# Earlier, per-batch placement of the delta-t chain in the static schedule of a fused Mamba-mixer and FFN kernel

A Trainium2 kernel in raw Bass, reviewed for correctness before it was run.

## The reference

~~~python
import numpy as np
import jax
import jax.numpy as jnp
def _softmax(x, axis=-1):
    return jax.nn.softmax(x, axis=axis)
def _gelu(x):
    return jax.nn.gelu(x, approximate=True)
def _silu(x):
    return jax.nn.silu(x)
def _sigmoid(x):
    return jax.nn.sigmoid(x)
def _layernorm(x, axis=-1, eps=1e-05):
    m = jnp.mean(x, axis=axis, keepdims=True)
    v = jnp.var(x, axis=axis, keepdims=True)
    return (x - m) / jnp.sqrt(v + eps)
def _scatter_add(tgt, idx, src, axis=0):
    return tgt.at[idx].add(src)
def _segment_sum(src, seg, n):
    return jax.ops.segment_sum(src, seg, n)
kernel_name = 'mk_xattn_ffn_d1_seqx_r8_b7a7e5'
def setup_inputs(seed: int=0):
    np.random.seed(seed)
    _w = jnp.asarray
    def _rec_inputs():
        import jax
        import jax.numpy as jnp
        _rk = jax.random.key(seed)
        x = 2.818e-05 + 1 * jax.random.normal(jax.random.fold_in(_rk, 1), (4, 256, 256), jnp.float32)
        _lenS = 256 - jax.random.randint(jax.random.fold_in(_rk, 7), (4,), 0, max(1, 256 // 4) + 1, jnp.int32)
        _lenS2 = 256 - jax.random.randint(jax.random.fold_in(_rk, 8), (4,), 0, max(1, 256 // 4) + 1, jnp.int32)
        _ctx_1024P = jax.random.normal(jax.random.fold_in(_rk, 11), (4, 16, 128), jnp.float32)
        _ctx_1024c = jax.random.dirichlet(jax.random.fold_in(_rk, 511), 0.3 * jnp.ones((16,), jnp.float32), (4, 256))
        _ctx_1024t = jnp.einsum('bsk,bkd->bsd', _ctx_1024c, _ctx_1024P)
        _ctx_1024t = _ctx_1024t * jax.lax.rsqrt(jnp.mean(jnp.square(_ctx_1024t)) + 1e-12) * 0.953939
        ctx_1024 = 7.22013e-05 + 1.00017 * (_ctx_1024t + 0.3 * jax.random.normal(jax.random.fold_in(_rk, 611), (4, 256, 128), jnp.float32))
        return (x, ctx_1024)
    x, ctx_1024 = _rec_inputs()
    def _L0_xattn_setup():
        import jax, jax.numpy as jnp
        import numpy as np
        B_, L_, D_MODEL = (4, 256, 128)
        D_STATE, D_CONV, EXPAND = (16, 4, 2)
        D_INNER = EXPAND * D_MODEL
        DT_RANK = (D_MODEL + 15) // 16
        def silu(x):
            return x * jax.nn.sigmoid(x)
        key = jax.random.key(seed)
        ks = jax.random.split(key, 10)
        f32 = jnp.float32
        hidden_states = jax.random.normal(ks[0], (B_, L_, D_MODEL), dtype=f32)
        z = jax.random.normal(ks[1], (B_, D_INNER, L_), dtype=f32)
        in_proj_w = jax.random.normal(ks[2], (D_INNER, D_MODEL), dtype=f32) * 0.02
        conv_w = jax.random.normal(ks[3], (D_INNER, 1, D_CONV), dtype=f32) * 0.1
        conv_b = jax.random.normal(ks[4], (D_INNER,), dtype=f32) * 0.02
        x_proj_w = jax.random.normal(ks[5], (DT_RANK + 2 * D_STATE, D_INNER), dtype=f32) * 0.02
        dt_proj_w = jax.random.uniform(ks[6], (D_INNER, DT_RANK), dtype=f32, minval=-DT_RANK ** (-0.5), maxval=DT_RANK ** (-0.5))
        dt = jnp.exp(jax.random.uniform(ks[7], (D_INNER,), dtype=f32, minval=np.log(0.001), maxval=np.log(0.1)))
        dt_proj_b = jnp.log(jnp.expm1(dt))
        A_log = jnp.log(jnp.broadcast_to(jnp.arange(1, D_STATE + 1, dtype=f32), (D_INNER, D_STATE)))
        D = jnp.ones((D_INNER,), f32)
        return {'hidden_states': hidden_states, 'z': z, 'in_proj_w': in_proj_w, 'conv_w': conv_w, 'conv_b': conv_b, 'x_proj_w': x_proj_w, 'dt_proj_w': dt_proj_w, 'dt_proj_b': dt_proj_b, 'A_log': A_log, 'D': D}
    _L0_xattn_all = _L0_xattn_setup()
    _L0_xattn_in = {k: v for k, v in _L0_xattn_all.items() if k in ('in_proj_w', 'conv_w', 'conv_b', 'x_proj_w', 'dt_proj_w', 'dt_proj_b', 'A_log', 'D')}
    del _L0_xattn_all
    def _L0_ffn_setup():
        import jax, jax.numpy as jnp
        import numpy as np
        EPS = 1e-05
        def rms_norm(x):
            return x * jax.lax.rsqrt(jnp.mean(x * x, axis=-1, keepdims=True) + EPS)
        def act_quant(x):
            scale = 127.0 / jnp.clip(jnp.max(jnp.abs(x), axis=-1, keepdims=True), 1e-05)
            q = jnp.clip(jnp.round(x * scale), -128.0, 127.0) / scale
            return x + jax.lax.stop_gradient(q - x)
        def weight_quant(w):
            scale = 1.0 / jnp.clip(jnp.mean(jnp.abs(w)), 1e-05)
            q = jnp.clip(jnp.round(w * scale), -1.0, 1.0) / scale
            return w + jax.lax.stop_gradient(q - w)
        def bitlinear158(x, w, b):
            xq = act_quant(rms_norm(x))
            wq = weight_quant(w)
            return jnp.einsum('bsd,od->bso', xq, wq) + b
        def layer_norm(x, g, b):
            mu = jnp.mean(x, axis=-1, keepdims=True)
            var = jnp.mean((x - mu) ** 2, axis=-1, keepdims=True)
            return (x - mu) * jax.lax.rsqrt(var + EPS) * g + b
        key = jax.random.key(seed)
        ks = jax.random.split(key, 3)
        d, inner = (256, 1024)
        x = jax.random.normal(ks[0], (4, 256, d), dtype=jnp.float32)
        w1 = jax.random.normal(ks[1], (inner, d), dtype=jnp.float32) * 0.02
        b1 = jnp.zeros((inner,), jnp.float32)
        ln_g = jnp.ones((inner,), jnp.float32)
        ln_b = jnp.zeros((inner,), jnp.float32)
        w2 = jax.random.normal(ks[2], (d, inner), dtype=jnp.float32) * 0.02
        b2 = jnp.zeros((d,), jnp.float32)
        return {'x': x, 'w1': w1, 'b1': b1, 'ln_g': ln_g, 'ln_b': ln_b, 'w2': w2, 'b2': b2}
    _L0_ffn_all = _L0_ffn_setup()
    _L0_ffn_in = {k: v for k, v in _L0_ffn_all.items() if k in ('w1', 'b1', 'ln_g', 'ln_b', 'w2', 'b2')}
    del _L0_ffn_all
    return {'x': x, 'ctx_1024': ctx_1024, 'L0_xattn_in_proj_w': _L0_xattn_in['in_proj_w'], 'L0_xattn_conv_w': _L0_xattn_in['conv_w'], 'L0_xattn_conv_b': _L0_xattn_in['conv_b'], 'L0_xattn_x_proj_w': _L0_xattn_in['x_proj_w'], 'L0_xattn_dt_proj_w': _L0_xattn_in['dt_proj_w'], 'L0_xattn_dt_proj_b': _L0_xattn_in['dt_proj_b'], 'L0_xattn_A_log': _L0_xattn_in['A_log'], 'L0_xattn_D': _L0_xattn_in['D'], 'L0_ffn_w1': _L0_ffn_in['w1'], 'L0_ffn_b1': _L0_ffn_in['b1'], 'L0_ffn_ln_g': _L0_ffn_in['ln_g'], 'L0_ffn_ln_b': _L0_ffn_in['ln_b'], 'L0_ffn_w2': _L0_ffn_in['w2'], 'L0_ffn_b2': _L0_ffn_in['b2']}
def reference(x, ctx_1024, L0_xattn_in_proj_w, L0_xattn_conv_w, L0_xattn_conv_b, L0_xattn_x_proj_w, L0_xattn_dt_proj_w, L0_xattn_dt_proj_b, L0_xattn_A_log, L0_xattn_D, L0_ffn_w1, L0_ffn_b1, L0_ffn_ln_g, L0_ffn_ln_b, L0_ffn_w2, L0_ffn_b2):
    import jax
    import jax.numpy as jnp
    def _L0_xattn_ref(hidden_states, z, in_proj_w, conv_w, conv_b, x_proj_w, dt_proj_w, dt_proj_b, A_log, D):
        import jax, jax.numpy as jnp
        import numpy as np
        B_, L_, D_MODEL = (4, 256, 128)
        D_STATE, D_CONV, EXPAND = (16, 4, 2)
        D_INNER = EXPAND * D_MODEL
        DT_RANK = (D_MODEL + 15) // 16
        def silu(x):
            return x * jax.nn.sigmoid(x)
        Bsz, L, _ = hidden_states.shape
        d_inner, _, d_conv = conv_w.shape
        dt_rank = dt_proj_w.shape[1]
        d_state = A_log.shape[1]
        x = jnp.einsum('bld,ed->bel', hidden_states, in_proj_w)
        xc = jax.lax.conv_general_dilated(x, conv_w, window_strides=(1,), padding=[(d_conv - 1, 0)], feature_group_count=d_inner, dimension_numbers=('NCH', 'OIH', 'NCH'))
        x = silu(xc + conv_b[None, :, None])
        x_dbl = jnp.einsum('bdl,ed->bel', x, x_proj_w)
        dt_low, Bm, Cm = jnp.split(x_dbl, [dt_rank, dt_rank + d_state], axis=1)
        dt = jnp.einsum('brl,dr->bdl', dt_low, dt_proj_w)
        dt = jax.nn.softplus(dt + dt_proj_b[None, :, None])
        A = -jnp.exp(A_log)
        dt_t = jnp.moveaxis(dt, -1, 0)
        B_t = jnp.moveaxis(Bm, -1, 0)
        C_t = jnp.moveaxis(Cm, -1, 0)
        u_t = jnp.moveaxis(x, -1, 0)
        def step(state, inp):
            d, b, c, u = inp
            dA = jnp.exp(d[..., None] * A)
            state = state * dA + (d * u)[..., None] * b[:, None, :]
            y = jnp.einsum('bdn,bn->bd', state, c)
            return (state, y)
        state0 = jnp.zeros((Bsz, d_inner, d_state), x.dtype)
        _, ys = jax.lax.scan(step, state0, (dt_t, B_t, C_t, u_t))
        y = jnp.moveaxis(ys, 0, 2)
        y = y + D[None, :, None] * x
        y = y * silu(z)
        return jnp.swapaxes(y, 1, 2)
    def _L0_ffn_ref(x, w1, b1, ln_g, ln_b, w2, b2):
        import jax, jax.numpy as jnp
        import numpy as np
        EPS = 1e-05
        def rms_norm(x):
            return x * jax.lax.rsqrt(jnp.mean(x * x, axis=-1, keepdims=True) + EPS)
        def act_quant(x):
            scale = 127.0 / jnp.clip(jnp.max(jnp.abs(x), axis=-1, keepdims=True), 1e-05)
            q = jnp.clip(jnp.round(x * scale), -128.0, 127.0) / scale
            return x + jax.lax.stop_gradient(q - x)
        def weight_quant(w):
            scale = 1.0 / jnp.clip(jnp.mean(jnp.abs(w)), 1e-05)
            q = jnp.clip(jnp.round(w * scale), -1.0, 1.0) / scale
            return w + jax.lax.stop_gradient(q - w)
        def bitlinear158(x, w, b):
            xq = act_quant(rms_norm(x))
            wq = weight_quant(w)
            return jnp.einsum('bsd,od->bso', xq, wq) + b
        def layer_norm(x, g, b):
            mu = jnp.mean(x, axis=-1, keepdims=True)
            var = jnp.mean((x - mu) ** 2, axis=-1, keepdims=True)
            return (x - mu) * jax.lax.rsqrt(var + EPS) * g + b
        h = jax.nn.silu(bitlinear158(x, w1, b1))
        h = jax.nn.gelu(h, approximate=False)
        h = layer_norm(h, ln_g, ln_b)
        return bitlinear158(h, w2, b2)
    x = x + _L0_xattn_ref(ctx_1024, _layernorm(x, axis=-1), L0_xattn_in_proj_w, L0_xattn_conv_w, L0_xattn_conv_b, L0_xattn_x_proj_w, L0_xattn_dt_proj_w, L0_xattn_dt_proj_b, L0_xattn_A_log, L0_xattn_D)
    x = x + _L0_ffn_ref(_layernorm(x, axis=-1), L0_ffn_w1, L0_ffn_b1, L0_ffn_ln_g, L0_ffn_ln_b, L0_ffn_w2, L0_ffn_b2)
    return x
_drawn_inputs = setup_inputs
def setup_inputs(seed=0):
    import zlib
    import numpy as np
    out = dict(_drawn_inputs(seed))
    spreads = {'L0_xattn_D': (1.0, 0.6),
     'L0_ffn_b1': (0.0, 2.0),
     'L0_ffn_ln_g': (1.0, 0.6),
     'L0_ffn_ln_b': (0.0, 2.0),
     'L0_ffn_b2': (0.0, 2.0)}
    factors = {'ctx_1024': 3.434,
     'L0_xattn_in_proj_w': 3.443,
     'L0_xattn_conv_w': 3.546,
     'L0_xattn_conv_b': 5.672,
     'L0_xattn_x_proj_w': 8.0,
     'L0_xattn_dt_proj_w': 8.0,
     'L0_xattn_dt_proj_b': 8.0,
     'L0_xattn_A_log': 8.0,
     'L0_ffn_w1': 8.0,
     'L0_ffn_w2': 7.887}
    for name, (base, spread) in spreads.items():
        noise = np.random.default_rng([zlib.crc32(name.encode()), seed]).standard_normal(out[name].shape)
        drawn = base * np.exp(spread * noise) if base else spread * noise
        out[name] = jnp.asarray(drawn.astype(out[name].dtype))
    for name, factor in factors.items():
        out[name] = (out[name] * factor).astype(out[name].dtype)
    return out
~~~

## The kernel before

This version passed the check below.

Parts that the change does not touch are left out, as marked.

~~~python
from contextlib import ExitStack
import concourse.bass as bass
from concourse import mybir
F32 = mybir.dt.float32
BF16 = mybir.dt.bfloat16
I32 = mybir.dt.int32
ACT = mybir.ActivationFunctionType
ALU = mybir.AluOpType
AX = mybir.AxisListType
P = 128
NB, L, D = 4, 256, 256
DM = 128
NS, R, TAPS = 16, 8, 4
HID = 1024
HALVES = D // P
SG = 4
GROUPS = NS // SG
UPB = HALVES * GROUPS
UNITS = NB * UPB
UW = SG * L
DA_RING, DBU_RING, ST_RING = 6, 2, 6
AHEAD = 3
TPB = L // P
TILES = NB * TPB
KB = HID // P
HSLOTS = 4
EPS = 1e-5
LEVELS = 127.0
ROUND = 12582912.0
SMALL_E = 2.0 ** -8
C_CONV, C_CB, C_DTB, C_D, C_A = 0, TAPS, TAPS + 1, TAPS + 2, TAPS + 3
CH = C_A + NS
XM = 2 * NS + R
STEPS = ("ln1", "root1", "quant1", "turn_q1", "add_b2", "copy_q1", "mm1", "silu", "gelu", "bn2", "root2a", "norm",
         "gain", "shift", "amax2", "square", "root2b", "scales2", "scale2", "quant2", "turn_q2", "copy_q2", "mm2", "res")
LAGS = ((2, 2, 3, 3, 4, 4, 5, 6, 6, 8, 8, 9, 10, 10, 11, 11, 11, 12, 13, 13, 13, 14, 14, 15),
        (2, 2, 3, 3, 4, 4, 5, 6, 6, 8, 8, 9, 10, 10, 11, 11, 11, 12, 13, 13, 13, 14, 14, 15),
        (2, 2, 3, 3, 4, 4, 4, 5, 5, 6, 6, 7, 7, 7, 8, 8, 8, 9, 9, 10, 10, 10, 11, 12),
        (2, 2, 3, 3, 4, 4, 4, 5, 5, 6, 6, 7, 7, 7, 8, 8, 8, 9, 9, 10, 10, 10, 11, 12))
APART = (0, 0, 0, 0, 0, 0, 0, 0, 0, 0, 0, 0, 1, 1, 1, 1, 1, 1, 1, 1, 1, 1, 1, 1)
GATE = (1, 1, 2)
DTLAG = {"xdbl": 0, "copy_xd": 1, "dtraw": 1, "dt_bias": 2, "dt_neg": 3, "dt_exp": 3, "dt_series": 3, "dt_mask": 4,
         "dt_sum": 4}
EARLY = {("z_root", 0): 0, ("silu_u", 1): 0, ("sum_weights", 0): 1, ("sum_weights", 1): 1, ("wsum", 0): 2,
         ("wmean", 0): 3, ("silu_u", 2): 4, ("silu_u", 3): 4, ("silu_z", 0): 4, ("silu_z", 1): 4, ("silu_z", 2): 4,
         ("silu_z", 3): 4, ("scale_weights", 0): 5, ("scale_weights", 1): 6, ("clip_weights", 0): 6,
         ("clip_weights", 1): 7}
VECTOR = ("wmean", "clip_weights", "dt_neg", "dt_mask", "dt_sum", "ln1", "quant1", "bn2", "gain", "amax2", "scales2", "res")
SCALAR = ("silu_u", "sum_weights", "silu_z", "scale_weights", "copy_xd", "dt_bias", "dt_exp", "copy_q1", "silu", "gelu", "norm", "square", "scale2", "copy_q2")
POOL = ("z_root", "dt_series", "root1", "add_b2", "root2a", "shift", "root2b", "quant2")
PER_TILE = ("mm1", "silu", "gelu", "bn2", "root2a", "norm", "gain", "shift", "amax2", "square", "root2b", "scales2",
            "scale2", "quant2", "turn_q2", "copy_q2", "mm2", "res")
def schedule():
    vec, act, pool, pe = {}, {}, {}, {}
    def put(table, at, *work):
        table.setdefault(at, []).append(work)
    def place(step, at, i):
        table = vec if step in VECTOR else act if step in SCALAR else pool if step in POOL else pe
        put(table, at, step, i)
    for b in range(1, NB):
        for step, lag in DTLAG.items():
            place(step, UPB * (b - 1) + lag, b)
    for (step, i), at in EARLY.items():
        place(step, at, i)
    for b in range(NB):
        for h in range(HALVES):
            e = UPB * b + GROUPS * (h + 1)
            put(vec, e + GATE[0], "gate", 2 * b + h)
            put(pe, e + GATE[1], "turn_y", 2 * b + h)
            put(vec, e + GATE[2], "x1", 2 * b + h)
        e = UPB * (b + 1)
        for step, lag, apart in zip(STEPS, LAGS[b], APART):
            if step in PER_TILE:
                for i in range(TPB):
                    place(step, e + lag + i * apart, TPB * b + i)
            else:
                place(step, e + lag, b)
    order = {"gate": -3, "turn_y": -2, "x1": -1}
    for table in (vec, pe):
        for works in table.values():
            works.sort(key=lambda w: order.get(w[0], 0))
    return vec, act, pool, pe, UNITS + max(LAGS[-1]) + 2
def mixer_ffn(nc, x, ctxT, inwT, xprojT, dtpT, chan, taps, w1T, w2T, rows, ident, spread, out):
    vec_at, act_at, pool_at, pe_at, END = schedule()
    with ExitStack() as ctx:
        def sb(name, shape, dt=F32):
            return ctx.enter_context(nc.sbuf_tensor(name, shape, dt))
        def sem(name):
            return ctx.enter_context(nc.semaphore(name))
        x_nat = sb("x_nat", [P, HALVES, NB, D])
        siluz = sb("siluz", [P, HALVES, NB, L])
        ctx_sb = sb("ctx_sb", [P, NB * L])
        inw_sb = sb("inw_sb", [P, D])
        taps_sb = sb("taps_sb", [P, TAPS, D])
        inw_taps = taps_sb
        xproj_sb = sb("xproj_sb", [P, HALVES, XM])
        dtp_sb = sb("dtp_sb", [XM, D])
        chan_sb = sb("chan_sb", [P, HALVES, CH])
        id_f = sb("id_f", [P, P])
        id_b = sb("id_b", [P, P], BF16)
        ones = sb("ones", [P, P])
        cv = sb("cv", [P, HALVES, NB, L])
        u = cv
        dt = sb("dt", [P, HALVES, 2, L])
        dtu = sb("dtu", [P, HALVES, 2, L])
        negA = sb("negA", [P, HALVES, NS])
        xd = sb("xd", [XM, NB, L])
        sp_v, sp_e, sp_ln, sp_mask, sp_ser = (sb(n, [P, HALVES, L]) for n in ("sp_v", "sp_e", "sp_ln", "sp_mask", "sp_ser"))
        bc = sb("bc", [P, GROUPS, 2, SG, L])
        dA = sb("dA", [P, DA_RING, UW])
        dBu = sb("dBu", [P, DBU_RING, UW])
        st = sb("st", [P, ST_RING, UW])
        yg = sb("yg", [P, 2, L])
        w1q = sb("w1q", [P, HALVES, HID], BF16)
        w2q = sb("w2q", [P, KB, D], BF16)
        rows_sb = sb("rows_sb", [P, 3 * HID + D])
        w_raw = sb("w_raw", [P, 2, 2048])
        hid = w_raw[:, :, :].rearrange("p a (b n) -> p (a b) n", b=2)
        xc = sb("xc", [P, TPB, D])
        q1 = sb("q1", [P, TPB, D], BF16)
        q1T = sb("q1T", [P, TPB, HALVES, P], BF16)
        diag = sb("diag", [P, 2, P])
        q2 = sb("q2", [P, 2, HID], BF16)
        q2T = sb("q2T", [P, 2, KB, P], BF16)
        junk = sb("junk", [P, HID], BF16)
        res = sb("res", [P, 2, D])
        stats = sb("stats", [P, 8 + 2 + 4, 6])
        zmv = sb("zmv", [P, HALVES * NB, 2])
        zr = sb("zr", [P, 4, HALVES * NB])
        mv1 = sb("mv1", [P, TPB, 2])
        amax1 = sb("amax1", [P, TPB])
        sm1 = sb("sm1", [P, 8, TPB])
        mv2 = sb("mv2", [P, 2, 2])
        am2 = sb("am2", [P, 2])
        sm2 = sb("sm2", [P, 2, 16])
        wabs = sb("wabs", [P, 2])
        wmean = sb("wmean", [P, 2, 2])
        m_half = sb("m_half", [P, 8])
        ps = ctx.enter_context(nc.psum_tensor("ps", [P, 8 * 512], F32))
        def bank(n, k=1):
            return ps[:, n * 512:(n + k) * 512]
        yacc = bank(0)[:, 0:L]
        head = bank(1)
        mm2, yT = bank(2)[:, 0:D], bank(2)[:, D:2 * D]
        tq = bank(3).bitcast(BF16)
        mm1 = [bank(4, 2), bank(6, 2)]
        xin = [bank(1), bank(7), bank(4), bank(5)]
        in_ctx0, in_ctx, in_inw, in_chan, in_taps, in_x, in_proj, in_dtp, in_id, in_w1, in_w2, in_rows = (
            sem("in_" + n) for n in ("ctx0", "ctx", "inw", "chan", "taps", "x", "proj", "dtp", "id", "w1", "w2", "rows"))
        spread_out = sem("spread_out")
        bc_in = [sem(f"bc_in{g}") for g in range(GROUPS)]
        out_done = [sem("out_done_even"), sem("out_done_odd")]
        consts_set, zeros_set, id_cast = sem("consts_set"), sem("zeros_set"), sem("id_cast")
        z_stats, z_aggr, z_small, z_ready = sem("z_stats"), sem("z_aggr"), sem("z_small"), sem("z_ready")
        expA_done, negA_ready = sem("expA_done"), sem("negA_ready")
        wabs_done, wsum_ready, wmean_step = sem("wabs_done"), sem("wsum_ready"), sem("wmean_step")
        w_scaled, w_clip = sem("w_scaled"), sem("w_clip")
        taps_scaled = sem("taps_scaled")
        xin_ready, conv_step, u_ready = sem("xin_ready"), sem("conv_step"), sem("u_ready")
        xdbl_ready, xd_copied, dtraw_ready = sem("xdbl_ready"), sem("xd_copied"), sem("dtraw_ready")
        dt_v, dt_negd, dt_e, dt_ln = sem("dt_v"), sem("dt_negd"), sem("dt_e"), sem("dt_ln")
        dt_ser, dt_step, dt_cp = sem("dt_ser"), sem("dt_step"), sem("dt_cp")
        dbu_done, exp_done, scanned, prod_done, summed = (
            sem(n) for n in ("dbu_done", "exp_done", "scanned", "prod_done", "summed"))
        gate_step, y_turned, x1_half = sem("gate_step"), sem("y_turned"), sem("x1_half")
        bn1_done, mv1_done, xc_done, amax1_done, root1_step, sc1_step = (
            sem(n) for n in ("bn1_done", "mv1_done", "xc_done", "amax1_done", "root1_step", "sc1_step"))
        q1_scaled, q1_done, q1_turned, q1T_done, b2_added = (
            sem(n) for n in ("q1_scaled", "q1_done", "q1_turned", "q1T_done", "b2_added"))
        diag_done, mm1_done, silu_done, gelu_done, bn2_done, mv2_done, root2a_step, norm_done, gained, shifted = (
            sem(n) for n in ("diag_done", "mm1_done", "silu_done", "gelu_done", "bn2_done", "mv2_done",
                             "root2a_step", "norm_done", "gained", "shifted"))
        amax2_done, sq_done, root2b_step, sc2_step, w_done, q2_done, q2_turned, q2T_done, mm2_done, res_done = (
            sem(n) for n in ("amax2_done", "sq_done", "root2b_step", "sc2_step", "w_done", "q2_done",
                             "q2_turned", "q2T_done", "mm2_done", "res_done"))
        def where(k):
            return k // UPB, k // GROUPS % HALVES, k % GROUPS
        block = ctx.enter_context(nc.Block())
        @block.sync
        def _(sp):
            sp.dma_start(ctx_sb[:, 0:L], ctxT[:, 0:L]).then_inc(in_ctx0, 16)
            sp.dma_start(chan_sb[:, :, :], chan).then_inc(in_chan, 16)
            sp.dma_start(ctx_sb[:, L:NB * L], ctxT[:, L:NB * L]).then_inc(in_ctx, 16)
            for h in range(HALVES):
                sp.dma_start(x_nat[:, h], x[:, h * P:(h + 1) * P, :].rearrange("b p d -> p b d")).then_inc(in_x, 16)
            sp.dma_start(w_raw[:, 0].rearrange("p (k n) -> p k n", k=HALVES),
                         w1T.rearrange("(k p) n -> p k n", p=P)).then_inc(in_w1, 16)
            sp.dma_start(w_raw[:, 1].rearrange("p (k n) -> p k n", k=KB),
                         w2T.rearrange("(k p) n -> p k n", p=P)).then_inc(in_w2, 16)
            def store(t):
                sp.wait_ge(res_done, t + 1)
                sp.dma_start(out[t // TPB, t % TPB * P:(t % TPB + 1) * P, :], res[:, t % 2, :])\
                    .then_inc(out_done[t % 2], 16)
            for b in range(NB):
                sp.wait_ge(xd_copied, b + 1)
                sp.dma_start(spread[b], xd[0:2 * NS, b, :]).then_inc(spread_out, 16)
                sp.wait_ge(spread_out, 16 * (b + 1))
                for g in range(GROUPS):
                    if b:
                        last = UPB * b - GROUPS + g
                        sp.wait_ge(dbu_done, last + 1)
                        sp.wait_ge(prod_done, last + 1)
                    sp.dma_start(bc[:, g].rearrange("p a s l -> p (a s l)"),
                                 spread[b, 2 * SG * g:2 * SG * (g + 1), :].rearrange("s l -> (s l)").partition_broadcast(P))\
                        .then_inc(bc_in[g], 16)
                if b == 0:
                    sp.dma_start(rows_sb[:, :], rows.partition_broadcast(P)).then_inc(in_rows, 16)
            for t in range(TILES):
                store(t)
            for s in out_done:
                sp.wait_ge(s, 16 * TILES // 2)
        @block.tensor
        def _(pe):
            turned, made = [0], [0]
            pe.wait_ge(in_inw, 16)
            pe.wait_ge(in_ctx0, 16)
            for h in range(HALVES):
                mm = nc.tensor.matmul(xin[0][:, h * L:(h + 1) * L], inw_sb[:, h * P:(h + 1) * P], ctx_sb[:, 0:L],
                                      start=True, stop=True)
            mm.then_inc(xin_ready, 1)
            def convolve(b):
                pe.wait_ge(in_ctx, 16)
                pe.wait_ge(taps_scaled, 1)
                for h in range(HALVES):
                    for s in range(TAPS):
                        mm = nc.tensor.matmul(xin[b][:, h * L + s:(h + 1) * L], inw_taps[:, s, h * P:(h + 1) * P],
                                              ctx_sb[:, b * L:(b + 1) * L - s], start=s == 0, stop=s == TAPS - 1)
                mm.then_inc(xin_ready, 1)
            def xdbl(b):
                if b == 0:
                    pe.wait_ge(in_proj, 16)
                else:
                    pe.wait_ge(dt_v, HALVES * b)
                pe.wait_ge(u_ready, b + 1)
                for h in range(HALVES):
                    mm = nc.tensor.matmul(head[0:XM, 0:L], xproj_sb[:, h, :], u[:, h, b, :], start=h == 0, stop=h == 1)
                mm.then_inc(xdbl_ready, 1)
            def dtraw(b):
                if b == 0:
                    pe.wait_ge(in_dtp, 16)
                pe.wait_ge(xd_copied, b + 1)
                for h in range(HALVES):
                    mm = nc.tensor.matmul(head[:, h * L:(h + 1) * L], dtp_sb[2 * NS:XM, h * P:(h + 1) * P],
                                          xd[2 * NS:XM, b, :], start=True, stop=True)
                mm.then_inc(dtraw_ready, 1)
            def sum_states(k):
                b, h, ng = where(k)
                if ng == 0 and k:
                    pe.wait_ge(gate_step, 2 * (k // GROUPS) - 1)
                pe.wait_ge(prod_done, k + 1)
                for i in range(SG):
                    mm = nc.tensor.matmul(yacc, id_f[:, :], st[:, k % ST_RING, i * L:(i + 1) * L],
                                          start=ng == 0 and i == 0, stop=ng == GROUPS - 1 and i == SG - 1)
                mm.then_inc(summed, 1)
            def wsum(_):
                pe.wait_ge(wabs_done, 2)
                pe.wait_ge(consts_set, 1)
                nc.tensor.matmul(bank(6)[:, 0:2], ones[:, :], wabs[:, :], start=True, stop=True).then_inc(wsum_ready, 1)
            def turn_y(g):
                pe.wait_ge(gate_step, 2 * g + 2)
                if g:
# ... lines 262 to 315 left out
            made_q1, made_q2 = [0], [0]
            work = {"wsum": wsum, "xdbl": xdbl, "dtraw": dtraw, "turn_y": turn_y, "turn_q1": turn_q1, "mm1": do_mm1,
                    "turn_q2": turn_q2, "mm2": do_mm2}
            xdbl(0)
            dtraw(0)
            convolve(1)
            convolve(2)
# ... lines 323 to 330 left out
        def _(act):
# ... lines 332 to 336 left out
            def silu_u(b):
# ... lines 338 to 345 left out
                ins.then_inc(u_ready, 1)
            def copy_xd(b):
                act.wait_ge(xdbl_ready, b + 1)
                nc.scalar.activation(xd[:, b, :], head[0:XM, 0:L], ACT.Copy).then_inc(xd_copied, 1)
            def dt_bias(b):
                act.wait_ge(dtraw_ready, b + 1)
                if b:
                    act.wait_ge(dt_step, 3 * b)
                for h in range(HALVES):
                    nc.scalar.activation(sp_v[:, h, :], head[:, h * L:(h + 1) * L], ACT.Identity,
                                         bias=chan_sb[:, h, C_DTB:C_DTB + 1]).then_inc(dt_v, 1)
            def dt_exp(b):
                act.wait_ge(dt_negd, b + 1)
                nc.scalar.activation(sp_e[:, :, :], sp_e[:, :, :], ACT.Exp).then_inc(dt_e, 1)
# ... lines 360 to 425 left out
            def silu_z(b):
                act.wait_ge(z_small, 4)
                for h in range(HALVES):
                    j = h * NB + b
                    nc.scalar.activation(siluz[:, h, b, :], x_nat[:, h, b, :], ACT.Silu,
                                         bias=zr[:, 3, j:j + 1], scale=zr[:, 1, j:j + 1]).then_inc(z_ready, 1)
            work = {"silu_u": silu_u, "silu_z": silu_z, "sum_weights": sum_weights, "copy_xd": copy_xd, "dt_bias": dt_bias, "dt_exp": dt_exp,
                    "scale_weights": scale_weights, "copy_q1": copy_q1, "silu": silu, "gelu": gelu, "norm": norm,
                    "square": square, "scale2": scale2, "copy_q2": copy_q2}
            silu_u(0)
            copy_xd(0)
            nc.scalar.preload_act_table_set("natural_log_exp_and_others")
            act.wait_ge(in_chan, 16)
            nc.scalar.activation(negA[:, :, :], chan_sb[:, :, C_A:CH], ACT.Exp).then_inc(expA_done, 1)
            dt_bias(0)
            dt_exp(0)
            for k in range(AHEAD):
                exps(k)
# ... lines 444 to 449 left out
        def _(pool):
# ... lines 451 to 456 left out
            def z_root(_):
# ... lines 458 to 465 left out
                ts(zr[:, 3, :], zr[:, 2, :], -1.0, None, ALU.mult).then_inc(z_small, 1)
            def dt_series(b):
                pool.wait_ge(dt_e, b + 1)
                if b:
# ... lines 470 to 516 left out
            def quant2(t):
# ... lines 518 to 522 left out
                ts(q2[:, t % 2, :], hid[:, t % HSLOTS], 1.0, -ROUND, ALU.mult, ALU.add).then_inc(q2_done, 1)
            work = {"z_root": z_root, "dt_series": dt_series, "root1": root1, "add_b2": add_b2, "root2a": root2a, "shift": shift,
                    "root2b": root2b, "quant2": quant2}
            for k in range(END):
# ... lines 527 to 531 left out
        def _(dve):
            ts, tt, stt = nc.vector.tensor_scalar, nc.vector.tensor_tensor, nc.vector.scalar_tensor_tensor
            def conv(b):
                n = 0
                dve.wait_ge(xin_ready, b + 1)
                for s in range(TAPS):
                    for h in range(HALVES):
# ... lines 539 to 546 left out
                        ins.then_inc(conv_step, 1)
            def dt_neg(b):
                dve.wait_ge(dt_v, HALVES * (b + 1))
                if b:
                    dve.wait_ge(dt_step, 3 * b)
                stt(out=sp_e[:, :, :], in0=sp_v[:, :, :], scalar=-1.0, in1=sp_v[:, :, :], op0=ALU.mult,
                    op1=ALU.min).then_inc(dt_negd, 1)
            def dt_mask(b):
                dve.wait_ge(dt_e, b + 1)
                ts(sp_mask[:, :, :], sp_e[:, :, :], SMALL_E, None, ALU.is_lt).then_inc(dt_step, 1)
                if b == 0:
                    ts(sp_ser[:, :, :], sp_e[:, :, :], -0.5, 1.0, ALU.mult, ALU.add).then_inc(dt_ser, 1)
                    dve.wait_ge(dt_ser, 1)
                    tt(sp_ser[:, :, :], sp_ser[:, :, :], sp_e[:, :, :], ALU.mult).then_inc(dt_ser, 1)
            def dt_sum(b):
                dve.wait_ge(dt_step, 3 * b + 1)
                dve.wait_ge(dt_ln, b + 1)
# ... lines 564 to 591 left out
            def clip_weights(i):
# ... lines 593 to 596 left out
                dve.wait_ge(w_clip, n + 1)
                ts(q, w_raw[:, i], 1.0, None, ALU.min).then_inc(w_clip, 1)
            def gate(g):
                b, h = g // 2, g % 2
# ... lines 601 to 629 left out
            def quant1(b):
# ... lines 631 to 638 left out
                dve.wait_ge(root1_step, 2 * b + 2)
                stt(out=s[6], in0=s[1], scalar=LEVELS / EPS, in1=s[5], op0=ALU.mult, op1=ALU.min).then_inc(sc1_step, 1)
                tt(s[3], s[2], s[1], ALU.mult).then_inc(sc1_step, 1)
                dve.wait_ge(sc1_step, n + 4)
# ... lines 643 to 684 left out
            def scales2(t):
# ... lines 686 to 694 left out
                dve.wait_ge(root2b_step, 2 * t + 2)
                stt(out=s[8], in0=s[5], scalar=LEVELS / EPS, in1=s[7], op0=ALU.mult, op1=ALU.min).then_inc(sc2_step, 1)
                tt(s[9], s[6], s[5], ALU.mult).then_inc(sc2_step, 1)
                dve.wait_ge(sc2_step, n + 4)
# ... lines 699 to 736 left out
            z_norm(0)
            dt_neg(0)
            dve.wait_ge(in_id, 16)
            nc.vector.tensor_copy(id_b[:, :], id_f[:, :]).then_inc(id_cast, 1)
            dt_mask(0)
            dt_sum(0)
            mult(0)
            work = {"z_norm": z_norm, "wmean": mean_weights, "conv": conv, "dt_neg": dt_neg, "dt_mask": dt_mask, "dt_sum": dt_sum, "clip_weights": clip_weights,
                    "gate": gate, "x1": add_x1, "ln1": ln1, "quant1": quant1, "bn2": bn2, "gain": gain,
                    "amax2": do_amax2, "scales2": scales2, "res": result}
# ... lines 747 to 753 left out
def kernel(x, ctx_1024, L0_xattn_in_proj_w, L0_xattn_conv_w, L0_xattn_conv_b, L0_xattn_x_proj_w,
# ... lines 755 to 780 left out
    args = [nc.dram_tensor(n, a.shape, mybir.dt.from_np(a.dtype), kind="ExternalInput").ap() for n, a in data.items()]
    spread = nc.dram_tensor("spread", (NB, 2 * NS, L), F32, kind="Internal").ap()
    out = nc.dram_tensor("out", (NB, L, D), F32, kind="ExternalOutput").ap()
# ... lines 784 to 787 left out
~~~

## The change

The chain that prepares the step sizes of the next batch (x_dbl projection, its copy, the dt projection, then softplus in pieces on three engines) used one table of unit lags, `DTLAG`, for batches 1 to 3. The change gives batch 1 its own table, which packs the chain into units 0 to 4, and starts batches 2 and 3 two units before the previous batch's units begin. The copied `xd` then reaches the `spread` and `bc` DMAs sooner, and softplus is off the critical path when the batch's first scan begins. Semaphores and buffers stay as they were; only the places in the schedule move.

~~~diff
--- before.py
+++ after.py
@@ -38,10 +38,12 @@
         (2, 2, 3, 3, 4, 4, 4, 5, 5, 6, 6, 7, 7, 7, 8, 8, 8, 9, 9, 10, 10, 10, 11, 12),
         (2, 2, 3, 3, 4, 4, 4, 5, 5, 6, 6, 7, 7, 7, 8, 8, 8, 9, 9, 10, 10, 10, 11, 12))
 APART = (0, 0, 0, 0, 0, 0, 0, 0, 0, 0, 0, 0, 1, 1, 1, 1, 1, 1, 1, 1, 1, 1, 1, 1)
 GATE = (1, 1, 2)
-DTLAG = {"xdbl": 0, "copy_xd": 1, "dtraw": 1, "dt_bias": 2, "dt_neg": 3, "dt_exp": 3, "dt_series": 3, "dt_mask": 4,
-         "dt_sum": 4}
+DTLAGS = ({"xdbl": 0, "copy_xd": 0, "dtraw": 1, "dt_bias": 1, "dt_neg": 2, "dt_exp": 2, "dt_series": 2, "dt_mask": 3,
+           "dt_sum": 4},
+          {"xdbl": -2, "copy_xd": -1, "dtraw": -1, "dt_bias": 0, "dt_neg": 1, "dt_exp": 1, "dt_series": 1, "dt_mask": 2,
+           "dt_sum": 3})
 EARLY = {("z_root", 0): 0, ("silu_u", 1): 0, ("sum_weights", 0): 1, ("sum_weights", 1): 1, ("wsum", 0): 2,
          ("wmean", 0): 3, ("silu_u", 2): 4, ("silu_u", 3): 4, ("silu_z", 0): 4, ("silu_z", 1): 4, ("silu_z", 2): 4,
          ("silu_z", 3): 4, ("scale_weights", 0): 5, ("scale_weights", 1): 6, ("clip_weights", 0): 6,
          ("clip_weights", 1): 7}
@@ -57,9 +59,9 @@
     def place(step, at, i):
         table = vec if step in VECTOR else act if step in SCALAR else pool if step in POOL else pe
         put(table, at, step, i)
     for b in range(1, NB):
-        for step, lag in DTLAG.items():
+        for step, lag in DTLAGS[min(b, 2) - 1].items():
             place(step, UPB * (b - 1) + lag, b)
     for (step, i), at in EARLY.items():
         place(step, at, i)
     for b in range(NB):
~~~

## The check

The check is the build for the chip, then a run in the instruction-level simulator with its race detector on. The run must end, and the outputs must be finite and agree with the reference within bounds. The ways it can end:

A. it passes
B. a data race: two accesses to the same memory (SBUF, PSUM or DRAM) that nothing orders, a PSUM bank conflict among them
C. a semaphore race: a wait that different increments can meet, or an increment or clear that is not ordered with a wait and can change what the wait sees
D. deadlock or hang: instructions wait on each other for ever, whether the build finds the cycle, the simulator stops, or the run times out
E. NaN or inf turns up in an output or on the way
F. wrong values: finite, but they differ from the reference by more than the check allows
G. a read of memory that was never written or still holds another tile's data, or an access out of bounds
H. the build refuses the kernel: no space, an operand or instruction that the hardware rules do not allow, or a check of the builder such as low-precision accumulation
I. the chip stops the program with an error

## The review, before the run

The change moves work among in-order instruction streams. It adds no access and no semaphore. The first risk is therefore a wait placed ahead of the work that satisfies it, and the second is a buffer reached too early.

**New places.** `UPB` is 8.
- Batch 1 uses `DTLAGS[0]` with base 0: `xdbl` 0, `copy_xd` 0, `dtraw` 1, `dt_bias` 1, `dt_neg`/`dt_exp`/`dt_series` 2, `dt_mask` 3, `dt_sum` 4.
- Batch 2 runs from 6 to 11 and batch 3 from 14 to 19.
- No place is negative, so no step is dropped.

**Order inside one place on ScalarE (least trust).** `put` appends. The loop over `DTLAGS` runs before `for (step, i), at in EARLY.items()`. The later sort covers only `for table in (vec, pe)`, so the ACT lists keep append order.
- `EARLY` holds `("silu_u", 1): 0`, and batch 1 now has `"copy_xd": 0`. The list becomes `act[0] = [("copy_xd", 1), ("silu_u", 1)]`. Under the old table `copy_xd` sat at 1, one place after `silu_u(1)`.
- `copy_xd(1)` begins with `act.wait_ge(xdbl_ready, b + 1)`, which needs 2. `xdbl(0)` supplies 1, so the second increment must come from `xdbl(1)` on TensorE.
- `xdbl(1)` has `pe.wait_ge(u_ready, b + 1)`, which also needs 2. The ACT prologue calls only `silu_u(0)`, so `u_ready` is 1. The second increment is at the end of `silu_u(1)`, behind `copy_xd(1)` on the same engine.
- This is a closed cycle: ACT `copy_xd(1)` → PE `xdbl(1)` → ACT `silu_u(1)`. The Trainium skill's page "Trainium Architecture — The Big Picture" gives each engine its own instruction stream, so nothing lets the later `silu_u(1)` overtake the stalled copy.
- An escape would need the hidden ACT loop to reorder its list. The six omitted lines have room for a plain loop, the `exps` call and the next block's decorator. The diff does not touch them.

**`head` (bank 1).** `xdbl(b)` waits `dt_v >= HALVES * b`, so `dt_bias(b-1)` has read the bank. `dtraw(b)` waits `xd_copied >= b + 1`, so the copy is out before the overwrite. `dt_bias(b)` waits `dtraw_ready`. Safe at any lag.

**`sp_v`, `sp_e`, `sp_mask`, `sp_ser`.** `dt_bias(b)` and `dt_neg(b)` wait `dt_step >= 3 * b`, which covers the whole previous `dt_sum`. `dt_exp`, `dt_series` and `dt_mask` follow through `dt_negd` and `dt_e`. Safe.

**`dt`/`dtu`, two slots.** `dt_sum(2)` moves from 12 to 11. The last units using batch 0's slot end at 7, and VectorE should have waited for their exponentials by then. `exps` runs only three units ahead, so `dt(2)`, ready at 11, precedes `exps(16)` at ACT place 13.

**`xd`, `spread`, `bc`.** `xd` has one slot per batch. The refill of `bc[:, g]` still waits `dbu_done` and `prod_done` at `last + 1`. An earlier copy cannot overrun it.

**Batches 2 and 3.** `silu_u(2)` and `silu_u(3)` are at 4, before `xdbl` at 6 and 14. `copy_xd` is one place after `xdbl`. No such inversion occurs there.

**Numerics, shapes, bounds, build rules.** Operands and arithmetic are unchanged, so nothing new arises.

The stall comes at ACT place 0, before any moved step could expose a race or a wrong value.

Chances: A 3%, B 1%, C 1%, D 93%, E 0.3%, F 0.7%, G 0.5%, H 0.4%, I 0.1%.

Forecast: D

## The result

The version deadlocked.

~~~text
DeadlockException: Deadlock detected!
simulate(): machine quiescent with 49 timeline(s) still parked — deadlock:
  core 0 I-1094: parked on SemWait { wait: SyncWait { sync_type: semaphore, id: 142, ant_name: Some("dt_e"), wait_mode: sem_ge_imm, wait_value: Some(2), wait_reg: None }, receive_overhead_ns: 8 }
  core 0 I-1427: parked on SemWait { wait: SyncWait { sync_type: semaphore, id: 140, ant_name: Some("dt_v"), wait_mode: sem_ge_imm, wait_value: Some(4), wait_reg: None }, receive_overhead_ns: 11 }
  core 0 I-177: parked on DeviceAcquire { device: Engine { engine: PE, component: WAIT_STAGE }, role: OTHER, parts: DeviceParts { mask: 65535, mode: 0 } }
  core 0 I-177: parked on SemWait { wait: SyncWait { sync_type: semaphore, id: 136, ant_name: Some("u_ready"), wait_mode: sem_ge_imm, wait_value: Some(2), wait_reg: None }, receive_overhead_ns: 29 }
  core 0 I-178: parked on DeviceAcquire { device: Engine { engine: PE, component: WAIT_STAGE }, role: OTHER, parts: DeviceParts { mask: 65535, mode: 0 } }
  core 0 I-180: parked on DeviceAcquire { device: Engine { engine: PE, component: WAIT_STAGE }, role: OTHER, parts: DeviceParts { mask: 65535, mode: 0 } }
  core 0 I-181: parked on DeviceAcquire { device: Engine { engine: PE, component: WAIT_STAGE }, role: OTHER, parts: DeviceParts { mask: 65535, mode: 0 } }
  core 0 I-182: parked on DeviceAcquire { device: Engine { engine: PE, component: WAIT_STAGE }, role: OTHER, parts: DeviceParts { mask: 65535, mode: 0 } }
  core 0 I-183: parked on DeviceAcquire { device: Engine { engine: PE, component: WAIT_STAGE }, role: OTHER, parts: DeviceParts { mask: 65535, mode: 0 } }
  core 0 I-185: parked on DeviceAcquire { device: Engine { engine: PE, component: WAIT_STAGE }, role: OTHER, parts: DeviceParts { mask: 65535, mode: 0 } }
  core 0 I-186: parked on DeviceAcquire { device: Engine { engine: PE, component: WAIT_STAGE }, role: OTHER, parts: DeviceParts { mask: 65535, mode: 0 } }
  core 0 I-188: parked on DeviceAcquire { device: Engine { engine: PE, component: ISSUE_QUEUE }, role: OTHER, parts: DeviceParts { mask: 65535, mode: 0 } }
  core 0 I-2140: parked on DeviceAcquire { device: Engine { engine: Activation, component: WAIT_STAGE }, role: OTHER, parts: DeviceParts { mask: 65535, mode: 0 } }
  core 0 I-2141: parked on DeviceAcquire { device: Engine { engine: Activation, component: WAIT_STAGE }, role: OTHER, parts: DeviceParts { mask: 65535, mode: 0 } }
[cut]
~~~

## The repair

A later version passed the same check. Against the failing version:

~~~diff
--- before.py
+++ after.py
@@ -53,23 +53,23 @@
 PER_TILE = ("mm1", "silu", "gelu", "bn2", "root2a", "norm", "gain", "shift", "amax2", "square", "root2b", "scales2",
             "scale2", "quant2", "turn_q2", "copy_q2", "mm2", "res")
 def schedule():
     vec, act, pool, pe = {}, {}, {}, {}
     def put(table, at, *work):
         table.setdefault(at, []).append(work)
     def place(step, at, i):
         table = vec if step in VECTOR else act if step in SCALAR else pool if step in POOL else pe
         put(table, at, step, i)
+    for (step, i), at in EARLY.items():
+        place(step, at, i)
     for b in range(1, NB):
         for step, lag in DTLAGS[min(b, 2) - 1].items():
             place(step, UPB * (b - 1) + lag, b)
-    for (step, i), at in EARLY.items():
-        place(step, at, i)
     for b in range(NB):
         for h in range(HALVES):
             e = UPB * b + GROUPS * (h + 1)
             put(vec, e + GATE[0], "gate", 2 * b + h)
             put(pe, e + GATE[1], "turn_y", 2 * b + h)
             put(vec, e + GATE[2], "x1", 2 * b + h)
         e = UPB * (b + 1)
         for step, lag, apart in zip(STEPS, LAGS[b], APART):
             if step in PER_TILE:
~~~

## Which parts matter

Each of these was run through the same check:

- only the part of the repair at lines 62 to 62 (from `for b in range(1, NB):`) of the failing version: failed with a data race ("RaceCondition: Single-core race (core 0) / READ(zr) without proper synchronization with prior op WRITE(zr) which is Pool instruction #15, but this READ is only synchronized with Pool instructions through #13. / Prior Instruction I-1121 :  PL TensorScalarPtr wait:S[consts_set]>=1 out=[dt.float32@zr_set:[[32, 128], [1, 8]]] in=[dt.float32@zmv_set+1:[[16, 128], [2, 8]], 0.00001] op0=AluOpType.add reverse0=False op1=AluOpType.bypass reverse1=False apply_transpose=False is_tensor_scalar_addr=False is_scalar_tensor_tensor=False is_tensor_tensor_scan=False nega")
- only the part of the repair at lines 65 to 66 (from `for (step, i), at in EARLY.items():`) of the failing version: deadlocked, as before

## Why

**The fault.** Batch 1's new table puts `"copy_xd": 0`, and `EARLY` already holds `("silu_u", 1): 0`. Both are ScalarE work. `put` appends, and the loop over `DTLAGS` runs before `for (step, i), at in EARLY.items():`. The later sort touches only `for table in (vec, pe)`. ScalarE's list for place 0 therefore reads `copy_xd(1)`, then `silu_u(1)`. Under the old table `copy_xd(1)` stood at place 1, behind `silu_u(1)`, so the append order did no harm.

**Order of events.** The code order on the two engines is as follows.
- ScalarE: `silu_u(0)` and `copy_xd(0)` in the prologue, later `copy_xd(1)`, then `silu_u(1)`.
- TensorE: `xdbl(0)` in the prologue, later `xdbl(1)` at place 0.

`copy_xd(1)` waits `xdbl_ready >= 2`. `xdbl(0)` gave 1, and the second increment ends `xdbl(1)`. `xdbl(1)` waits `u_ready >= 2`. `silu_u(0)` gave 1, and the second increment ends `silu_u(1)`, which stands behind the stalled copy. ScalarE waits for TensorE, TensorE waits for ScalarE, and neither can go on.

**The message.**
- I-177 is parked on `u_ready` with value 2, which fits `xdbl(1)`. The PE instructions listed after it are parked at PE's wait stage or issue queue.
- `dt_v` at 4 is `HALVES * (b + 1)` for b = 1, the wait of `dt_neg(1)` on VectorE.
- `dt_e` at 2 fits `dt_series(1)` on Pool. `dt_mask(1)` has the same wait but stands behind `dt_neg(1)`.
- I-2140 and I-2141 are parked at Activation's wait stage.

The waits on `dt_v` and `dt_e` lie downstream of the cycle. ScalarE's own wait on `xdbl_ready` does not appear in the printed part of the message.

**The repair.** It moves the `EARLY` loop ahead of the `DTLAGS` loop, so place 0 becomes `silu_u(1)`, then `copy_xd(1)`. `silu_u(1)` raises `u_ready` to 2, `xdbl(1)` runs, and the copy follows. The order of work itself is corrected, so this is a cure; no check is silenced.

The two parts form one move, and the runs of single parts show that neither stands alone.
- The insertion alone places every `EARLY` step twice. That run ended in a race on `zr`: a Pool write #15 against a read synchronized only through #13. The printed write goes to row 0 of `zr`; `silu_z` reads rows 1 and 3, and the message does not print the reader. It would fit the later steps of a second `z_root`, whose waits on `z_small` the first one had already met; those lines are left out. The race comes from the duplication and is not a second fault of the change.
- The removal alone leaves every `EARLY` step out. `silu_u(1)` is then never issued, `u_ready` cannot reach 2, and the run deadlocked.

**Other effects of the move.** Two more lists hold both kinds of step: ScalarE place 1 (`dt_bias(1)` and `sum_weights`) and VectorE place 3 (`dt_mask(1)` and `wmean`). Their order changes too. No printed line makes a cycle there, but the bodies of `sum_weights` and `mean_weights` are left out, and no run isolates these two lists. The new lags of batches 2 and 3 put no step into a list that holds an `EARLY` step, and the cycle closes at place 0 without them; the passing version keeps them.

Putting batch 1's `copy_xd` back to lag 1 should also break the cycle; not run.

## On a chip

The fault would hang a chip too: the two engines wait on semaphores that only work behind those waits can raise. The Trainium skill's PSUM page calls the ScalarE queue strict FIFO, so `silu_u(1)` could not overtake the copy, and its page on debugging hangs lists unsatisfiable semaphore waits as a cause of hangs. No chip run is shown.

## The review in hindsight

The review was right, in both letter and cause. The deciding step was to write out the merged list instead of comparing place numbers: "The list becomes `act[0] = [("copy_xd", 1), ("silu_u", 1)]`." It then counted `u_ready` and `xdbl_ready` to 1 each from the prologues and closed the cycle through `xdbl(1)`. The message confirms the TensorE half with `u_ready` at 2.

It also noted that the sort leaves the ScalarE table alone, which closed the most likely escape, and it named the omitted ScalarE loop as the place where an escape would have to lie. The passing repair changes only list order, so it settles that point.

One small weakness lies away from the fault. The `dt`/`dtu` paragraph says VectorE "should have waited", which is a supposition with no quoted line behind it. The passing version keeps those lags.

## What to carry to other kernels

When a static schedule is built by appending to per-place lists, moving a step into an occupied place makes the order of the building loops part of the program. Write out the merged list of each engine for every place that gained a step, and follow each wait in it back through the other engines, to see whether it needs work that stands later on the same engine, in this place or a later one. A sort that covers some tables leaves the others in append order. Moving a placement loop is one edit with two halves: inserting without removing ended in a race here, and removing without inserting deadlocked.
